# A change to a kernel

A Trainium2 kernel in raw Bass. Each change is traced through the code before it is run; then its result is given, and at the end why.

## The kernel

This version passes the check below. Parts that the changes do not touch are left out, as marked.

~~~python
import numpy as np
import concourse.bass as bass
from concourse import mybir
from contextlib import ExitStack, contextmanager
F32 = mybir.dt.float32
BF16 = mybir.dt.bfloat16
U32 = mybir.dt.uint32
F32R = mybir.dt.float32r
ALU = mybir.AluOpType
ACT = mybir.ActivationFunctionType
AX = mybir.AxisListType
B = 64
# ... lines 13 to 21 left out
NT = ROWS // 128
ET = (NPATCH + 2) // 2
NPAIR = (SEQ - 1) // 2
WT = NPAIR // 2
# ... lines 26 to 116 left out
def program(nc, xp, emb, txt, w_lin, w_qkv, w_out, b_out, cnt, ident_h, mask_h, rope_h,
# ... lines 118 to 129 left out
    with ctx:
        def sb(name, shape, dt=F32):
            return ctx.enter_context(nc.sbuf_tensor(name, shape, dt))
# ... lines 133 to 141 left out
        def sem(name):
            return ctx.enter_context(nc.semaphore(name))
        bank = [ctx.enter_context(nc.psum_tensor(f"bank{i}", [128, 512], F32)) for i in range(8)]
        @contextmanager
        def over():
            with ExitStack() as own:
                yield lambda name, shape, dt=F32: own.enter_context(nc.sbuf_tensor(name, shape, dt))
        with over() as own:
            w12 = [own(f"w12_{s}", [128, 2 * KC, FF])[:] for s in range(2)]
            w3s = [own(f"w3s{s}", [128, FC, D])[:] for s in range(2)]
        with over() as own:
            w12l = [own(f"w12l{s}", [128, 2 * KC, FF], F32R)[:] for s in range(2)]
            w3l = [own(f"w3l{s}", [128, FC, D], F32R)[:] for s in range(2)]
            w12h = [own(f"w12h{s}", [128, 2 * KC, FF], F32R)[:] for s in range(2)]
            w3h = [own(f"w3h{s}", [128, FC, D], F32R)[:] for s in range(2)]
            xmh, xml = (own(f"xm{n}", [128, KC * R], F32R)[:] for n in "hl")
            hTh, hTl = (own(f"hT{n}", [128, FC, R], F32R)[:] for n in "hl")
            m_cols = 4 * 3 * KC * FF + 2 * KC * R + 2 * FC * R
        mem = sb("mem", [128, 34880])
        ident = sb("ident", [128, 128])
# ... lines 162 to 201 left out
        h_sb = carve(ab, 128, NT, D)
# ... lines 203 to 238 left out
        l_tr, l_oT, l_mm, l_h1, l_mv, l_rs, l_u = (
            sem(n) for n in ("l_tr", "l_oT", "l_mm", "l_h1", "l_mv", "l_rs", "l_u"))
# ... lines 241 to 353 left out
        FIRST = [(ident[:], ident_h), (wl_sb[:], w_lin), (wqkv_sb[:], w_qkv)]
# ... lines 355 to 360 left out
        def _(sp):
# ... lines 362 to 377 left out
            sp.dma_start(h_sb[B:2 * B, 3:8, :], txt[B:2 * B, 0:5, :]).then_inc(a_txt, 16)
# ... lines 379 to 383 left out
            sp.dma_start(h_sb[B:2 * B, 8:LAST, :], txt[B:2 * B, 5:LAST - 3, :]).then_inc(a_text, 16)
            sp.dma_start(h_sb[:, LAST, :], txt[:, LAST - 3, :]).then_inc(a_text, 16)
            load_a(7)
            for j in range(WT):
# ... lines 388 to 402 left out
            for j in range(WT - 4, WT):
                store_l(j)
            sp.wait_ge(l_st[0], 32 * (WT // 2 + 1))
            sp.wait_ge(l_st[1], 32 * (WT // 2))
# ... lines 407 to 453 left out
            with pairs(sp, 2, WT - 1) as j:
                c_step(j, 0)
                c_step(j + 1, 1)
            c_step(WT - 1, 0)
# ... lines 458 to 480 left out
                             xs_d[bass.ds(at, rows), :].rearrange("(m p) n -> p m n", p=128)).then_inc(m_x[s], 16)
                sp.dma_start(b1s[s][:], b1[bass.ds(ex, 1), :, :].rearrange("o p c -> (o p) c")).then_inc(m_w[s], 16)
                sp.dma_start(b2s[s][:], b2[bass.ds(ex, 1), :, :].rearrange("o p c -> (o p) c")).then_inc(m_w[s], 16)
            def load_down(j, s):
                need(sp, m_yo, j - 1)
                apart(sp)
                ex = expert(j)
                sp.dma_start(w3s[s], w3[bass.ds(ex, 1), :, :].rearrange("o (c p) f -> (o p) c f", p=128))\
                  .then_inc(m_w3[s], 16)
                sp.dma_start(b3s[s][:], b3[bass.ds(ex, 1), :].partition_broadcast(128)
                             .rearrange("p o n -> p (o n)")).then_inc(m_b3[s], 16)
            def load_m(j, s, rows):
                sp.wait_ge(m_hT, FC * (j - 1))
                sp.wait_ge(m_meta, j - 1)
                apart(sp)
                load_x(j, s, rows)
                load_w12(j, s)
                load_down(j, s)
            sp.wait_ge(d_exp, 1)
            load_w12(0, 0)
            sp.wait_ge(s_zeroed, 16 * (1 + SPARE * R // 128 // ZR))
            sp.wait_ge(s_pad, 16 * E)
            for n, (lo, hi) in enumerate(GROUPS):
                sp.wait_ge(s_out[n], 32 * (hi - lo))
            def load_slot(p, k):
                j, s = slot(p, k)
                if isinstance(j, int) and j < 2:
                    if j == 1:
                        load_w12(j, s)
                    load_x(j, s, R)
                    load_down(j, s)
                else:
                    load_m(j, s, rows_in(k))
            each_slot(load_slot)
            for s in range(2):
                sp.wait_ge(o_st[s], sent_before(HALF, 0, s))
        @block.tensor
        def _(pe):
            psE = [bank[0][:, 0:D], bank[1][:, 0:D]]
            psT = [bank[2][:, 0:D], bank[3][:, 0:D]]
            psX2, psV, psL = ([bank[n][:, q * D:(q + 1) * D] for q in range(2)] for n in (2, 3, 1))
            psKV, psQ = [bank[4], bank[6]], [bank[5][:, 0:D], bank[7][:, 0:D]]
            def transposes(dst, src):
                for c in range(KC):
                    last = pe.transpose(dst[:, c * 128:(c + 1) * 128], src[:, c * 128:(c + 1) * 128], ident[:])
                return last
            def embed(n):
                s = n % 2
                ps = psE[embed_bank(n)]
                pe.wait_ge(a_xin[s], (n // 2 + 1) * 32)
                need(pe, a_h0, n if n > 8 else n - 1)
                for c in range(PC):
                    pe.matmul(ps, xin[s][:, c, :], wl_sb[:, c, :], start=(c == 0), stop=False)
                pe.matmul(ps, erow[s][:, 0:128], erow[s][:, 128:], start=False, stop=True).then_inc(a_emb, 1)
            def turns(*pair):
                need(pe, a_xnT, pair[0])
                for a in pair:
                    pe.wait_ge(a_xn, a + 1)
                    transposes(psX2[a % 2], xn[a % 2]).then_inc(a_tr, 1)
            def project(a):
                s = a % 2
                pe.wait_ge(a_xnT, a + 1)
                need(pe, a_qkv, a - 1)
                for dst, lo, hi in ((psQ[s], 0, D), (psKV[s], D, 3 * D)):
                    for c in range(KC):
                        last = pe.matmul(dst[:, 0:hi - lo], xnT[:, s, c * 128:(c + 1) * 128],
                                         wqkv_sb[:, c, lo:hi], start=(c == 0), stop=(c == KC - 1))
                last.then_inc(a_mm, 1)
            def gather(j):
                pe.wait_ge(w_av, j + 1)
                need(pe, l_oT, j)
                for q in range(2):
                    for c in range(KC):
                        for k in range(KV6 // 2):
                            last = pe.matmul(psV[q][:, c * 128:(c + 1) * 128], wval[:, q, k, c * 128:(c + 1) * 128],
                                             ident[:], start=(k == 0), stop=(k == KV6 // 2 - 1))
                last.then_inc(l_tr, 1)
            def l_project(j):
                need(pe, l_h1, 2 * j)
                edge = 0 if j == 0 else 2 if j == WT - 1 else 1
# ... lines 561 to 567 stand in the diff
                        last = pe.matmul(psL[q], oT[:, q, c * 128:(c + 1) * 128], wout_sb[:, c, :], start=False,
                                         stop=(c == KC - 1))
                last.then_inc(l_mm, 1)
            for n in range(3):
                embed(n)
            pe.wait_ge(s_qkvw, 16)
            turns(0, 1)
            project(0)
            project(1)
            embed(3)
            embed(4)
            turns(2, 3)
            project(2)
            project(3)
            turns(4)
            project(4)
            embed(5)
            embed(6)
            for j in range(WT + 2):
                if j == 2:
                    pe.wait_ge(s_const, 16 * len(CONSTS))
                    pe.wait_ge(s_bias, 2)
                new = [turn_of(i) for i in new_tiles(j, 4)]
                if new:
                    turns(*new)
                if j >= 2:
                    gather(j - 2)
                for a in new:
                    project(a)
                if j + 7 < len(EMB):
                    embed(j + 7)
                if j >= 2:
                    l_project(j - 2)
            pe.wait_ge(l_h1, NT - 1)
            pe.wait_ge(a_qkv, NT)
            pe.wait_ge(s_setup, 1)
            psA, psB, psX = bank[0], bank[1], bank[0]
            psO, psS, psP, psR = bank[2:4], bank[4:6], bank[6], bank[7]
            def x_turn(g, s):
                pe.wait_ge(b_in[s], ((g - s) // 2 + 1) * 16 if isinstance(g, int) else (g - s) * 8 + 16)
                need(pe, b_kb, g)
                for par in range(2):
                    for m in range(2):
                        o = par * 2 * SP_ + m * SP_
                        last = pe.transpose(psX[:, o:o + SP_], xg[s][:, m, par:D:2], ident[0:SP_, 0:SP_])
                last.then_inc(b_xt, 1)
            def project_a(g):
                pe.wait_ge(b_rope, g + 1)
                for c in range(KC):
                    last = pe.matmul(psA[:, 4 * SP_:6 * SP_], wk_sb[:, c, :], xr[:, c, :],
                                     start=(c == 0), stop=(c == KC - 1))
                last.then_inc(b_qa, 1)
            def project_b(g):
                need(pe, b_eb, g)
                for u in range(2):
                    for c in range(KC):
                        pe.matmul(psB[:, u * 2 * SP_:(u + 1) * 2 * SP_], wq_sb[:, c, u, :], xr[:, c, :],
                                  start=(c == 0), stop=(c == KC - 1))
                for m in range(2):
                    o = 4 * SP_ + m * 64
                    for c in range(KC):
                        last = pe.matmul(psB[0:SP_, o:o + 64], xr[:, c, m * SP_:(m + 1) * SP_], wv_sb[:, c, :],
                                         start=(c == 0), stop=(c == KC - 1))
                last.then_inc(b_qb, 1)
            def scores(g, s, u):
                n = 4 * g + u
                m = u // 2
                if u == 0:
                    pe.wait_ge(b_ea, g + 1)
                    pe.wait_ge(b_kb, g + 1)
                if u == 1:
                    pe.wait_ge(b_eb, g + 1)
                need(pe, b_p, n - 1)
                ps = psS[u % 2][:, 0:CW]
                pe.matmul(ps, ident_b[:], mask_b[:].rearrange("p g k -> p (g k)"),
                          start=True, stop=False, skip_group_check=True)
                pe.matmul(ps, qT[s][:, m, u % 2, :], kbd[s][:, m, :, 0:TM],
                          start=False, stop=True, skip_group_check=True).then_inc(b_s, 1)
            def p_turn(g, u):
                n = 4 * g + u
                pe.wait_ge(b_e, n + 1)
                need(pe, b_pt, n)
                for r in range(2):
                    last = pe.transpose(psP[:, r * 128:(r + 1) * 128],
                                        p_sb[u][:, 2 * r:2 * r + 2, :].rearrange("p g k -> p (g k)"), ident[:])
# ... lines 653 to 675 left out
            def tail_turn(r):
                pe.wait_ge(r_e, r + 1)
                for gr in range(G):
                    last = pe.transpose(psR[0:SP_, gr * 128:(gr + 1) * 128], p_r[:, gr, :], ident[:])
# ... lines 680 to 733 left out
            psXT = [bank[4][:, 0:D], bank[5][:, 0:D]]
            psG = [bank[6], bank[7]]
            def c_turn(i):
                j, q = i // 2, i % 2
                if q == 0:
                    pe.wait_ge(c_in[j % 2], 32 * (j // 2 + 1) if j < WT else 32 * (WT // 2) + 16)
# ... lines 740 to 797 left out
            psM = [bank[0], bank[1]]
            psH = [bank[2 + k] for k in range(4)]
            psY = [bank[6], bank[7]]
            def m_turn(p, k):
# ... lines 802 to 804 left out
                for c in range(KC):
                    for m in range(rows_in(k) // 128):
                        last = pe.transpose(psM[s][:, c * R + m * 128:c * R + (m + 1) * 128],
                                            xm[s][:, m, c * 128:(c + 1) * 128], ident[:])
# ... lines 809 to 828 left out
            def m_down(p, q):
                j, s = slot(p, q)
                need(pe, m_yo, j - 1)
                pe.wait_ge(m_w3lo, W3P * (j + 1))
                for m in range(rows_in(q) // 128):
                    parts = [(k, h, w) for k in range(FC) for h, w in ((hTh, w3h[s]), (hTh, w3l[s]), (hTl, w3h[s]))]
                    for n, (k, h, w) in enumerate(parts):
                        if m == 0 and n % 3 == 0:
                            pe.wait_ge(m_hl, FC * j + k + 1)
                        last = pe.matmul(psY[s][:, m * D:(m + 1) * D], h[:, k, m * 128:(m + 1) * 128],
                                         w[:, k, :], start=(n == 0), stop=(n == len(parts) - 1))
                last.then_inc(m_y, 1)
            m_turn(0, 0)
            def m_step(p, k):
                m_up(p, k)
                if k + 1 < SIX:
                    m_turn(p, k + 1)
                elif not (isinstance(p, int) and p == HALF - 1):
                    m_turn(p + 1, 0)
                m_down(p, k)
            each_slot(m_step)
        @block.scalar
        def _(act):
            psT = [bank[2][:, 0:D], bank[3][:, 0:D]]
            psE = [bank[0][:, 0:D], bank[1][:, 0:D]]
            def h0_out(n):
                act.wait_ge(a_emb, n + 1)
                e, ps = EMB[n], psE[embed_bank(n)]
                if e < 17:
                    act.copy(h_sb[0:B, 2 * e, :], ps[0:B, :])
                    last = act.copy(h_sb[0:B, 2 * e + 1, :], ps[B:2 * B, :])
                    if n == HALO:
                        last = act.copy(hh, ps)
                elif e == 17:
                    act.copy(h_sb[B:2 * B, 0, :], ps[0:B, :])
                    last = act.copy(h_sb[B:2 * B, 1, :], ps[B:2 * B, :])
                else:
                    last = act.copy(h_sb[B:2 * B, 2, :], ps[0:B, :])
                last.then_inc(a_h0, 1)
            def a_norm(a):
                s, i = a % 2, tile_of(a)
                act.wait_ge(a_rs, a + 1)
                need(act, a_tr, a - 1)
                act.activation(xn[s][:], hh if i is None else h_sb[:, i, :], ACT.Identity,
                               bias=r1[s][:, 2:3], scale=r1[s][:, 1:2]).then_inc(a_xn, 1)
            def l_norm(i, dst):
                s = norm_of(i) % 2
                act.wait_ge(l_rs, norm_of(i) + 1)
                act.activation(u_sb[:, i, :], h_sb[:, i, :], ACT.Identity, bias=lr[s][:, 4:5], scale=lr[s][:, 2:3])
                act.activation(dst, h_sb[:, i, :], ACT.Identity, bias=lr[s][:, 5:6], scale=lr[s][:, 3:4])\
                   .then_inc(l_u, 1)
            def l_norms(j):
                need(act, l_st[j % 2], (j // 2) * 32)
                for q in range(2):
                    l_norm(2 * j + q, usl[j % 2][:, q])
            def a_turned(*pair):
                act.wait_ge(a_tr, pair[-1] + 1)
                need(act, a_mm, pair[0])
                turned = bank[2][:, :].rearrange("p (s n) -> p s n", s=2)
                half_ = slice(0, 2) if len(pair) == 2 else slice(pair[0] % 2, pair[0] % 2 + 1)
                act.copy(xnT[:, half_, :], turned[:, half_, :]).then_inc(a_xnT, len(pair))
            def qkv_out(a):
                s, i = a % 2, tile_of(a)
                ps = bank[4 + 2 * s]
                act.wait_ge(a_mm, a + 1)
                if i is None:
                    act.copy(kv[B:2 * B, 0, :], ps[0:B, :])
                    act.copy(kv[B:2 * B, 1, :], ps[B:2 * B, :]).then_inc(a_qkv, 1)
                    return
                need(act, w_qk, i // 2 - 1)
                act.copy(qs[i // 2 % 2][:, i % 2, :], bank[5 + 2 * s][:, 0:D])
                if i < 2:
                    act.copy(later[0:B, i, :], ps[B:2 * B, :])
                need(act, w_av, (i - 8) // 2 + 1 if i >= SLOTS else 0)
                act.copy(kv[:, (i + 2) % SLOTS, :], ps[:, :]).then_inc(a_qkv, 1)
            def w_exp_tile(j):
                act.wait_ge(w_sub, j + 1)
                e = ew[:].rearrange("p w q k -> p (w q k)")
                act.activation(e, e, ACT.Exp, scale=float(D) ** -0.5).then_inc(w_exp, 1)
            def l_turned(j):
# ... lines 909 to 917 stand in the diff
            a_norm(0)
            a_norm(1)
            a_turned(0, 1)
            a_norm(2)
            qkv_out(0)
            qkv_out(1)
            h0_out(3)
            h0_out(4)
            a_norm(3)
            a_turned(2, 3)
            a_norm(4)
            a_turned(4)
            qkv_out(2)
            qkv_out(3)
            qkv_out(4)
            h0_out(5)
            h0_out(6)
            a_norm(5)
            a_norm(6)
            for j in range(WT + 4):
                if new_tiles(j, 4):
                    a_turned(*(turn_of(i) for i in new_tiles(j, 4)))
                if 2 <= j < WT + 2:
                    l_turned(j - 2)
                if j == 0:
                    act.wait_ge(s_const, 16 * len(CONSTS))
                    act.copy(bout_h[:], bout_sb[:])
                    act.copy(cnt_r[:], cnt_sb[:]).then_inc(s_bias, 1)
                for n, i in enumerate(new_tiles(j, 4)):
                    if n == 1:
                        w_exp_tile(j)
                    qkv_out(turn_of(i))
                if j < WT and not new_tiles(j, 4):
                    w_exp_tile(j)
                if j == 3:
                    l_norm(LAST, hh)
                if j >= 4:
                    l_norms(j - 4)
                if j == WT - 2:
                    act.wait_ge(w_av, WT - 3)
                    for n in range(2):
                        last = act.copy(kv[0:B, (LAST + n + 2) % SLOTS, :], later[0:B, n, :])
                    last.then_inc(w_edge, 1)
                if j + 7 < len(EMB):
# ... lines 962 to 969 stand in the diff
                    rows = slice(i * TM, (i + 1) * TM)
                    q = psB[rows, u * 2 * SP_:(u + 1) * 2 * SP_].rearrange("p (m t) -> p m t", m=2)
                    act.copy(qT[s][rows, :, u, i * TM:(i + 1) * TM], q[:, :, 0:TM])
                    last = act.copy(qt[s][rows, :, i, u * TR:(u + 1) * TR], q[:, :, TM:SP_])
                return last
            def evac_a(g, s):
                act.wait_ge(b_qb, g + 1)
                q_out(s, 0).then_inc(b_ea, 1)
            def evac_b(g, s, q):
                need(act, b_pv, 4 * (g - 1))
                q_out(s, 1)
                for m in range(2):
                    o = 4 * SP_ + m * 64
                    v = psB[0:SP_, o:o + 64].rearrange("p (g d) -> p g d", g=G)
                    for h in range(2):
                        act.copy(vbd[s][h * TM:(h + 1) * TM, m, :, h * VW:h * VW + HD], v[0:TM, h:G:2, :])
                    last = act.copy(vt[:, q, m, :, 0:HD], v)
                last.then_inc(b_eb, 1)
            def b_exp(g, u):
                n = 4 * g + u
                act.wait_ge(b_p, n + 1)
                p = p_sb[u][:].rearrange("p g k -> p (g k)")
                act.activation(p, p, ACT.Exp, scale=float(HD) ** -0.5).then_inc(b_e, 1)
            def b_pT(g, u):
                n = 4 * g + u
                act.wait_ge(b_t, n + 1)
                need(act, b_pv, n - 1)
                act.copy(pT[u % 2][:].rearrange("p r q -> p (r q)"), psP[:, 0:CW]).then_inc(b_pt, 1)
            def tail_exp(r):
                act.wait_ge(r_p, r + 1)
                p = p_r[:].rearrange("p g k -> p (g k)")
                act.activation(p, p, ACT.Exp, scale=float(HD) ** -0.5).then_inc(r_e, 1)
            def tail_pT(r):
                act.wait_ge(r_t, r + 1)
                need(act, r_pv, r)
                act.copy(pT_r[:].rearrange("p g q -> p (g q)"), psR[0:SP_, :]).then_inc(r_pt, 1)
            def b_group(g, r, k):
                s, odd = k % 2, k % 2 == 1
                n = g if isinstance(g, int) else 2
                if n >= NGRP:
                    return
                b_exp(g, 1)
                b_exp(g, 2)
                if n < NGRP - 1:
                    evac_a(g + 1, 1 - s)
                b_pT(g, 0)
                if n < NGRP - 1:
                    if odd:
                        need(act, r_pv, r + k // 2)
                    evac_b(g + 1, 1 - s, (k + 1) % 4)
                if odd:
                    tail_exp(r + k // 2)
                b_pT(g, 1)
                b_exp(g, 3)
                if odd:
                    tail_pT(r + k // 2)
                b_pT(g, 2)
                if n < NGRP - 1:
                    b_exp(g + 1, 0)
                b_pT(g, 3)
            act.wait_ge(s_setup, 1)
            evac_a(0, 0)
            evac_b(0, 0, 0)
            b_exp(0, 0)
            quads(act, b_group)
            b_group(NGRP, NGRP // 2, 0)
            psXT = [bank[4][:, 0:D], bank[5][:, 0:D]]
            def c_aTe(i):
                act.wait_ge(c_tr, i + 1)
                need(act, c_mm, i - 1)
                act.copy(aT[i % 2][:], psT[i % 2]).then_inc(c_aT, 1)
            def c_x2Te(i):
                act.wait_ge(c_xtr, i + 1)
                need(act, c_rt, i - 1)
                act.copy(x2T[i % 2][:], psXT[i % 2]).then_inc(c_x2T, 1)
            def c_copy(i):
                act.wait_ge(c_x2, i + 1)
                act.copy(img[:, ring(i), 1, 0:D], img[:, ring(i), 0, 0:D]).then_inc(c_img, 1)
            def c_square(i):
                act.wait_ge(c_h2, i + 1)
# ... lines 1050 to 1057 left out
            def numbers(n):
                lo, hi = GROUPS[n]
                act.wait_ge(g_sl, n + 1)
                act.copy(slot_u[:, :, lo:hi], slot_f[:, :, lo:hi]).then_inc(g_idx, 1)
# ... lines 1062 to 1082 left out
            psM = [bank[0], bank[1]]
            def m_silu(p, q, k):
# ... lines 1085 to 1090 left out
                act.activation(sil[k % 2][:, 0:rows], bank[2 + k % 4][:, 0:rows], ACT.Silu, bias=b1s[s][:, k:k + 1])\
                   .then_inc(m_sil, 1)
            def m_hhigh(p, q, k):
# ... lines 1094 to 1097 left out
                act.copy(hTh[:, k, 0:rows], hT[k % 2][:, 0:rows]).then_inc(m_hh, 1)
            def m_in(p, q):
# ... lines 1100 to 1102 left out
                act.copy(high, turned).then_inc(m_xh, 1)
            def w12_high(j, s, p):
# ... lines 1105 to 1107 left out
                act.copy(w12h[s][:, :, cols], w12[s][:, :, cols]).then_inc(m_whi, 1)
            def w3_high(j, s, p):
# ... lines 1110 to 1112 left out
                act.copy(w3h[s][:, rows, :], w3s[s][:, rows, :]).then_inc(m_w3hi, 1)
# ... lines 1114 to 1145 left out
        def _(pool):
# ... lines 1147 to 1152 left out
            def a_scale(a):
# ... lines 1154 to 1157 left out
                ca(nc.gpsimd.tensor_scalar(r1[s][:, 0:1], mv[s][:, 1:2], 1e-5, None, ALU.add))
# ... lines 1159 to 1164 left out
            def l_scale(i):
# ... lines 1166 to 1170 left out
                nc.gpsimd.tensor_scalar(lr[s][:, 0:1], lmv[s][:, 1:2], 1e-5, None, ALU.add)
                cl(nc.gpsimd.tensor_scalar(lr[s][:, 1:2], lmv[s][:, 1:2], 1.0 + 1e-6, 1e-11, ALU.mult, ALU.add))
# ... lines 1173 to 1177 left out
            def w_weights(j):
# ... lines 1179 to 1181 left out
                edge = E + 120 + (0 if j == 0 else 4 if j == WT - 1 else 2)
# ... lines 1183 to 1189 left out
                g.tensor_tensor(dst[:, :, 2:4], ew[:, 0, :, 2:4], ew[:, 1, :, 0:2], ALU.add).then_inc(w_wt, 1)
            for j in range(WT + 3):
# ... lines 1192 to 1194 left out
                for i in new_tiles(j, 6):
                    a_scale(turn_of(i))
                if j < WT:
                    w_weights(j)
                if j == 2:
                    l_scale(LAST)
                if j >= 3:
                    l_scale(2 * (j - 3))
                    l_scale(2 * (j - 3) + 1)
            pool.wait_ge(s_zeroed, 16 * (1 + SPARE * R // 128 // ZR))
            def scale(n):
                lo, hi = GROUPS[n]
                pool.wait_ge(c_sq, hi)
                nc.gpsimd.tensor_scalar(mse[:, lo:hi], ms[:, lo:hi], 1e-6, None, ALU.add).then_inc(g_ms, 1)
                pool.wait_ge(g_ms, n + 1)
                nc.gpsimd.tensor_tensor(rms[:, lo:hi], mse[:, lo:hi], half[:, 0:1].to_broadcast([128, hi - lo]),
                                        ALU.pow).then_inc(g_r, 1)
            scale(0)
            for n, (lo, hi) in enumerate(GROUPS):
                pool.wait_ge(g_meta, n + 1)
                pool.wait_ge(g_idx, n + 1)
                for i in range(lo, hi):
                    if i == max(lo, hi - 4) and n + 1 < len(GROUPS):
                        scale(n + 1)
                    pool.wait_ge(c_img, i + 1)
                    for k in range(2):
                        nc.gpsimd.indirect_dma_start(
                            out=xs_d[:, :], out_offset=bass.IndirectOffsetOnAxis(ap=slot_u[:, k, i:i + 1], axis=0),
                            in_=img[:, ring(i), k, :], in_offset=None).then_inc(s_out[n], 16)
            stored(pool, c_st, 0, NT)
            def m_rows(p, k):
                j, s = slot(p, k)
                parts = rows_in(k) // 128
                pool.wait_ge(m_x[s], (j - s) * 8 + 16)
                need(pool, m_sc, j - 1)
                need(pool, o_st[s], sent_before(p, k, s))
                apart(pool)
                for m in range(parts):
                    nc.gpsimd.tensor_copy(idm[s][m][:], xm[s][:, m, XC - 1:XC])
                nc.gpsimd.tensor_copy(wm[s][:, 0:parts], xm[s][:, 0:parts, D]).then_inc(m_meta, 1)
            def m_add(p, k):
                j, s = slot(p, k)
                pool.wait_ge(m_sc, j + 1)
                pool.wait_ge(m_meta, j + 1)
                need(pool, o_st[1 - s], sent_before(p, k, 1 - s))
                apart(pool)
                for m in range(rows_in(k) // 128):
                    nc.gpsimd.indirect_dma_start(
                        out=out_f[:, :], out_offset=bass.IndirectOffsetOnAxis(ap=idm[s][m][:], axis=0),
                        in_=ym[s][:, m], in_offset=None, compute_op=ALU.add).then_inc(o_st[s], 16)
            m_rows(0, 0)
            def m_step(p, k):
                if k + 1 < SIX:
                    m_rows(p, k + 1)
                elif not (isinstance(p, int) and p == HALF - 1):
                    m_rows(p + 1, 0)
                m_add(p, k)
            each_slot(m_step)
        @block.vector
        def _(dve):
            v = nc.vector
            psE = [bank[0][:, 0:D], bank[1][:, 0:D]]
            ca = Chain(dve, a_ch, 1)
            def a_stats(a):
                s, i = a % 2, tile_of(a)
                dve.wait_ge(a_h0, embeds_before(i))
                if i is not None and i >= 3:
                    dve.wait_ge(a_txt, 16)
                if i is not None and i >= 8:
                    dve.wait_ge(a_text, 32)
                ca.tile(a)
                ca(v.bn_stats(st[s][:], hh if i is None else h_sb[:, i, :]))
                need(dve, a_rs, a - 1)
                v.bn_aggr(mv[s][:], st[s][:]).then_inc(a_mv, 1)
            cl = Chain(dve, l_ch, 1)
            def l_stats(i):
                n = norm_of(i)
                s = n % 2
                cl.tile(n)
                cl(v.bn_stats(lst[s][:], h_sb[:, i, :]))
# ... lines 1275 to 1280 stand in the diff
            cv = Chain(dve, w_cv, 1)
            def w_scores(j):
                cw.tile(j)
                if j == 0:
                    dve.wait_ge(s_ring, 1)
                if j == WT - 1:
                    dve.wait_ge(w_edge, 1)
                dve.wait_ge(a_qkv, turn_of(min(2 * j + 3, LAST - 1)) + 1)
                for lo, hi, first in pieces(j):
                    shape = [128, 2, hi - lo, D]
                    last = v.tensor_tensor(prod[:, :, lo:hi, :], qs[j % 2].unsqueeze(2).to_broadcast(shape),
                                           kv[:, first:first + hi - lo, 0:D].unsqueeze(1).to_broadcast(shape), ALU.mult)
                last.then_inc(w_qk, 1)
                dve.wait_ge(w_qk, j + 1)
                cw(v.tensor_reduce(sc[:].rearrange("p q h k -> p q k h"),
                                   prod.rearrange("p q k (h d) -> p q k h d", h=H), AX.X, ALU.add))
                need(dve, w_wt, j)
                win = bass.AP(sc[:].tensor, sc[:].offset, [list(sc[:].ap[0]), [2, 2], [KV6, 32], [1, 4]])
                cw(v.tensor_reduce(smax[:], win, AX.X, ALU.max))
                v.tensor_tensor(ew[:], win, smax[:].unsqueeze(3).to_broadcast([128, 2, 32, 4]), ALU.subtract)\
                 .then_inc(w_sub, 1)
            def w_sums(j):
                dve.wait_ge(w_exp, j + 1)
                cw(v.tensor_reduce(esum[:], ew[:], AX.X, ALU.add))
                cw(v.reciprocal(erec[:], esum[:]))
                dve.sem_inc(w_rec, 1)
            def w_values(j):
                cv.tile(j)
                dve.wait_ge(w_wt, j + 1)
                need(dve, l_tr, j)
                for q in range(2):
                    for lo, hi, first in pieces(j):
                        weight = w6[j % 2][:, q * H:(q + 1) * H, lo:hi].rearrange("p h k -> p k h").unsqueeze(3)
                        last = v.tensor_tensor(wval[:, q, lo:hi, :].rearrange("p k (h d) -> p k h d", h=H),
                                               kv[:, first:first + hi - lo, D:2 * D]
                                               .rearrange("p k (h d) -> p k h d", h=H),
                                               weight.to_broadcast([128, hi - lo, H, HD]), ALU.mult)
                cv(last)
                v.tensor_tensor(wval[:, :, 0:3, :], wval[:, :, 0:3, :], wval[:, :, 3:6, :], ALU.add).then_inc(w_av, 1)
            for a in range(7):
                a_stats(a)
            dve.wait_ge(s_const, 16 * len(CONSTS))
            for j in range(WT + 3):
                if j < WT:
                    w_scores(j)
                for i in new_tiles(j, 6):
                    a_stats(turn_of(i))
                if j == 2:
                    dve.wait_ge(a_text, 32)
                    l_stats(LAST)
                if j >= 3:
                    l_ready(2 * (j - 3))
                    l_ready(2 * (j - 3) + 1)
                if j < WT:
                    w_sums(j)
                if 1 <= j <= WT:
                    w_values(j - 1)
                if j == 0:
                    dve.wait_ge(s_bias, 1)
                    v.tensor_tensor(bout_l[:], bout_sb[:], bout_h[:].bitcast(F32), ALU.subtract).then_inc(s_bias, 1)
            v.memset(vt[:].rearrange("p k m g d -> p (k m g d)"), 1.0)
            for s in range(2):
                v.memset(qT[s][:], 0.0)
                v.memset(qt[s][:], 0.0)
                for h in range(2):
                    half_rows = slice(h * TM, (h + 1) * TM)
                    v.memset(vbd[s][half_rows, :, :, h * VW:(h + 1) * VW], 1.0)
                    v.memset(vbd[s][half_rows, :, :, (1 - h) * VW:(2 - h) * VW], 0.0)
            for g in range(G):
                v.tensor_copy(mask_b[:, g, :], mask_f[:, 0:TM])
                v.tensor_copy(mask_r[:, g, :], mask_f[:, TM:TM + SP_])
            v.tensor_copy(ident_b[:], ident[:])
            for c in range(KC):
                v.tensor_scalar(rwn_sb[:, c, :], rw_sb[:, c, :], n2c_sb[:, c:c + 1], None, ALU.mult)
            v.tensor_copy(tri_b[:], route_f[:, 0:128])
            v.tensor_copy(ones_b[:], route_f[:, 128:256])
            for n in range(2):
                v.tensor_scalar(rope_e[:, n, :], rope_sb[:, n, :], n1w_sb[:, 0:1], None, ALU.mult)
            v.tensor_scalar(rope_o[:, 0, :], rope_sb[:, 1, :], n1w_sb[:, 1:2], -1.0, ALU.mult, ALU.mult)
            v.tensor_scalar(rope_o[:, 1, :], rope_sb[:, 0, :], n1w_sb[:, 1:2], None, ALU.mult)
            dve.drain().then_inc(s_setup, 1)
            dve.wait_ge(s_setup, 1)
            psX, psO, psS, psR = bank[0], bank[2:4], bank[4:6], bank[7]
            cr = Chain(dve, b_ch, 2)
            def b_rotate(g, s):
# ... lines 1366 to 1374 left out
                v.tensor_tensor(xr[:], ra[:], rb_[:], ALU.add).then_inc(b_rope, 1)
# ... lines 1376 to 1417 left out
            def b_keys(g, s):
# ... lines 1419 to 1421 left out
                keys = bank[0][:, 4 * SP_:6 * SP_].rearrange("p (m t) -> p m t", m=2).unsqueeze(2).to_broadcast(shape)
# ... lines 1423 to 1456 left out
            psG = [bank[6], bank[7]]
            cd = Chain(dve, d_ch, 200)
            cd.tile(0)
            def c_h(i):
# ... lines 1461 to 1465 left out
                v.tensor_tensor(img[:, ring(i), 0, 0:D], psE[i % 2], u_sb[:, i, :], ALU.add).then_inc(c_h2, 1)
            def c_result(i):
# ... lines 1468 to 1470 left out
                v.tensor_tensor(resc[s][:], img[:, ring(i), 0, 0:D], h_sb[:, i, :], ALU.add).then_inc(c_res, 1)
# ... lines 1472 to 1477 left out
            def choose(n, k):
# ... lines 1479 to 1481 left out
                if k == 0:
# ... lines 1483 to 1486 left out
                    cd(v.tensor_tensor(lg[:, lo:hi, :], lg[:, lo:hi, :], rb_sb[:].unsqueeze(1).to_broadcast(shape),
                                       ALU.add))
# ... lines 1489 to 1495 left out
                if k == 0:
                    cd(v.scalar_tensor_tensor(lg[:, lo:hi, :], oh[:, 0, lo:hi, :], -3.0e38, lg[:, lo:hi, :],
                                              ALU.mult, ALU.add))
                else:
                    v.tensor_tensor(om_b[:, lo:hi, :], oh[:, 0, lo:hi, :], oh[:, 1, lo:hi, :], ALU.add)\
# ... lines 1501 to 1503 left out
            def place(n):
# ... lines 1505 to 1507 left out
                cd(v.tensor_tensor(slotv[:, lo:hi, :],
                                   psG[n % 2][:, 128:128 + (hi - lo) * E].rearrange("p (t e) -> p t e", e=E),
                                   expc[:, 0:E].unsqueeze(1).to_broadcast(shape), ALU.add))
                cd(v.tensor_tensor(oh[:, :, lo:hi, :], oh[:, :, lo:hi, :],
                                   slotv[:, lo:hi, :].unsqueeze(1).to_broadcast([128, 2, hi - lo, E]), ALU.mult))
                v.tensor_reduce(slot_f[:, :, lo:hi], oh[:, :, lo:hi, :], AX.X, ALU.add).then_inc(g_sl, 1)
            def total(n):
# ... lines 1515 to 1517 left out
                cd(v.tensor_reduce(dst[:], om_b[:, lo:hi, :].rearrange("p t e -> p e t"), AX.X, ALU.add))
                if n:
                    dve.wait_ge(g_pre, n + 1)
                    cd(v.tensor_tensor(count[:], count[:], acc_f[:], ALU.add))
                v.tensor_copy(acc_b[:], count[:]).then_inc(g_acc, 1)
            def weigh(n):
# ... lines 1524 to 1526 left out
                cd(v.tensor_scalar(wsum[:, lo:hi], tdiff[:, lo:hi], 1.0, None, ALU.add))
# ... lines 1528 to 1562 left out
            v.tensor_tensor(spare_u[:], count[0:1, :], expc[0:1, 0:E], ALU.add).then_inc(d_pad, 1)
# ... lines 1564 to 1567 left out
            cd(v.tensor_reduce(ntile[:], cmp[:], AX.X, ALU.add))
# ... lines 1569 to 1571 left out
            cd(v.tensor_tensor_scan(tend[:, 0, :], ones, pairs_e, 0.0, ALU.mult, ALU.add))
            cd(v.tensor_tensor_scan(tend[:, 1, :], ones, single[:], 0.0, ALU.mult, ALU.add))
            cd(v.tensor_scalar(jump[:], pairs_e, -float(R), float(CAP), ALU.mult, ALU.add))
# ... lines 1575 to 1578 left out
            cd(v.tensor_reduce(eidx[:], ecmp[:], AX.X, ALU.add))
            cd(v.tensor_scalar(eidx[:], eidx[:], float(E - 1), None, ALU.min))
            cd(v.tensor_tensor(ecmp[:], ecmp[:], jump[:].unsqueeze(1).to_broadcast(shape), ALU.mult))
            cd(v.tensor_reduce(erow_f[:], ecmp[:], AX.X, ALU.add))
            cd(v.scalar_tensor_tensor(erow_f[:], place_no[:, 0:FULL + EXTRA], float(R), erow_f[:], ALU.mult, ALU.add))
            cd(v.scalar_tensor_tensor(cand[:, 0, 0:E], pairs_e, float(R), expc[0:1, 0:E], ALU.mult, ALU.add))
# ... lines 1585 to 1588 left out
            cd(v.tensor_scalar(eighth[:, 1:2], cand[:, 0, E - 1:E], -float(E * CAP), None, ALU.add))
            cd(v.tensor_tensor(eighth[:, 2:3], eighth[:, 0:1], eighth[:, 1:2], ALU.mult))
            v.scalar_tensor_tensor(row_u[:, :, 0:SIX - 1], first_free[:].rearrange("p (a b) -> p a b", a=HALF),
                                   eighth[:, 2:3], erow_f[:, 0:FULL].rearrange("p (a b) -> p a b", a=HALF),
                                   ALU.mult, ALU.add)
# ... lines 1594 to 1597 left out
            v.scalar_tensor_tensor(over_row, half_no, float(R // 2), erow_f[:, FULL:].unsqueeze(2).to_broadcast(extra),
                                   ALU.mult, ALU.add)
            v.tensor_copy(over_ex, eidx[:, FULL:].unsqueeze(2).to_broadcast(extra))
            v.tensor_scalar(cand[:, 2, E:], place_no[:, 0:2 * EXTRA], total_s, None, ALU.add)
# ... lines 1602 to 1605 left out
            cd(v.tensor_scalar(cand[:, 0, :], cand[:, 0, :], -float(E * CAP), None, ALU.add))
# ... lines 1607 to 1613 left out
            cd(v.tensor_reduce(hsum[:], hval[:], AX.X, ALU.add))
            v.tensor_scalar(row_u[:, :, SIX - 1], hsum[:, 0, :], float(E * CAP), None, ALU.add)
            v.tensor_copy(eidx_u[:, :, SIX - 1], hsum[:, 1, :]).then_inc(d_exp, 1)
            psM = [bank[0], bank[1]]
# ... lines 1618 to 1633 left out
            def m_hidden(p, q, k):
# ... lines 1635 to 1638 left out
                v.scalar_tensor_tensor(hT[k % 2][:, 0:rows], bank[2 + k % 4][:, R:R + rows], b2s[s][:, k:k + 1],
                                       sil[k % 2][:, 0:rows], ALU.add, ALU.mult).then_inc(m_hT, 1)
# ... lines 1641 to 1644 left out
            def m_yout(p, q):
# ... lines 1646 to 1650 left out
                v.tensor_tensor(ym[s][:, 0:parts], bank[6 + s][:, 0:parts * D].rearrange("p (m n) -> p m n", m=parts),
                                b3s[s][:].unsqueeze(1).to_broadcast([128, parts, D]), ALU.add).then_inc(m_yo, 1)
# ... lines 1653 to 1755 left out
~~~

## The check

Each version is built for the chip and then run in the instruction-level simulator with its race detector on. The run must end, and the outputs must be finite and agree with the reference within bounds. A version can fail by a data race, a semaphore race, a deadlock, NaN or inf, wrong values, a read of memory that it has not written, or a refusal by the build. The simulator fills memory that was never written with NaN and refuses most reads of bytes that still belong to an earlier tile. The race detector takes semaphore waits and drains, with what follows from them, as order. Queue order serves between TensorE's matmuls and transposes, except in the row-tile case below; on another engine it does not order a compute instruction's write after an earlier compute instruction's read, whatever the distance. It also counts as data races, when nothing orders them, two engines on one PSUM bank and 32-partition quadrant, reads included; two matmuls from different row tiles of one tiling mode into one bank and quadrant; and two Pool instructions in which different Q7 cores both read or both write the same 16 partitions, the cores being counted from each operand's start partition. A wait on an engine's compute instruction covers its earlier compute instructions. Most reads of SBUF or PSUM bytes last written under another tensor's name are refused, padding included.

## Change 1, to the kernel above

~~~diff
--- before.py
+++ after.py
@@ -561,7 +561,6 @@
                 for q in range(2):
                     for n, row in enumerate((bout_h, bout_l)):
                         pe.matmul(psL[q], cnt_r[:, edge, :], row[:], start=(n == 0), stop=False)
-                    pe.matmul(psL[q], ident[:], h_sb[:, 2 * j + q, :], start=False, stop=False)
                     if q == 0:
                         pe.wait_ge(l_oT, j + 1)
                     for c in range(KC):
@@ -909,9 +908,6 @@
                 act.wait_ge(l_tr, j + 1)
                 need(act, l_mm, j)
                 act.copy(oT[:].rearrange("p q n -> p (q n)"), bank[3][:, :]).then_inc(l_oT, 1)
-            def h1_out(j):
-                act.wait_ge(l_mm, j + 1)
-                act.copy(h_sb[:, 2 * j:2 * j + 2, :].rearrange("p q n -> p (q n)"), bank[1][:, :]).then_inc(l_h1, 2)
             h0_out(0)
             h0_out(1)
             h0_out(2)
@@ -962,8 +958,6 @@
                     h0_out(j + 7)
                 for i in new_tiles(j, 6):
                     a_norm(turn_of(i))
-                if 2 <= j < WT + 2:
-                    h1_out(j - 2)
             psA, psB, psP, psR = bank[0], bank[1], bank[6], bank[7]
             def q_out(s, u):
                 for i in range(2):
@@ -1275,6 +1269,10 @@
                 need(dve, l_rs, n - 1)
                 v.bn_aggr(lmv[s][:], lst[s][:]).then_inc(l_mv, 1)
             def l_ready(i):
+                if i % 2 == 0:
+                    dve.wait_ge(l_mm, i // 2 + 1)
+                    own = h_sb[:, i:i + 2, :].rearrange("p q n -> p (q n)")
+                    v.tensor_tensor(own, bank[1][:, :], own, ALU.add).then_inc(l_h1, 2)
                 dve.wait_ge(l_h1, i // 2 * 2 + 2)
                 l_stats(i)
             cw = Chain(dve, w_ch, 4)
~~~

### Trace

1. Hunks in order.
   - PE `l_project`: the identity matmul that added `h_sb[:, 2*j+q, :]` into `psL[q]` (bank 1) goes.
   - ACT: `h1_out` goes (wait `l_mm`, copy bank 1 to `h_sb`, inc `l_h1` by 2), and so does its call at the end of the loop body.
   - DVE `l_ready(i)`: for even i it waits `l_mm >= i//2+1`, adds bank 1 to `h_sb[:, i:i+2, :]` in place and incs `l_h1` by 2.

2. Accumulation. Does `psL[q]` still open and close properly? The bias pair starts with `start=(n == 0)`, and the last oT matmul has `stop=(c == KC - 1)`. The start for q=1 clears the bank's written bits, but group q=0 is finished by then and its data stays. h is added once, on DVE.

3. Operands. `own` flattens two adjacent tiles into [128, 2*D], matching bank 1's 512 fp32 as the removed copy did. One input is PSUM, the other SBUF, the output fp32 SBUF. The Trainium skill's VectorE limit is one PSUM tensor input, which is met. Exact overlap of input and output in a two-source fp32 op is elementwise, and no 2-port mode applies.

4. Counts. Pair 0 sets `l_h1` to 2, pair 1 to 4, pair WT-1 to 2*WT. Both calls for a pair wait for `i // 2 * 2 + 2`, so i=0 and i=1 wait for 2. PE's final wait is `NT - 1`, the total that the old increments also had to reach. All printed increments are now on DVE, so there is no mixed producer.

5. Bank 1. Can PE overwrite it during the DVE read? `need(pe, l_h1, 2 * j)` before `l_project(j)` requires pair j-1's add to be complete. After the loop `pe.wait_ge(l_h1, NT - 1)` precedes the use of bank 1 as `psB`. For pair 0, earlier ACT reads of bank 1 come from embeds. PE iteration 2 runs `embed(9)`, which needs `a_h0` at 9, so `h0_out(7)` and `h0_out(8)` are complete. The body of `embed_bank` is left out, but the switch to `n if n > 8` fits a single bank 0 from then on. No conflict appears.

6. Write over `h_sb` tile i. Earlier accesses are ACT's `h0_out`, text DMAs, DVE's first `bn_stats` and ACT's `a_norm`. DVE queue order would not order its write after its own earlier read. However, `bn_stats` leads to `a_mv`, the pool's `a_rs`, `a_norm`, `a_xn`, PE's `turns`, then `l_mm`, on which DVE waits. DMA tiles were awaited by `a_txt`/`a_text` in `a_stats`. Every older access is ordered.

7. Reads after the write. `bn_stats` waits for `l_h1`. ACT's `l_norm` waits on `l_rs`, which comes through the pool from `l_mv`, later than the add. Phase C's DVE reads are later than those waits.

8. Deadlock? PE iteration j, `l_project(j-2)`, now needs pair j-3, added in DVE iteration j, after `w_scores(j)` and `a_stats(new_tiles(j, 6))`.
   - j=3: the add of pair 0 needs `l_mm` 1, from PE iteration 2. There `l_project(0)` needs zero; `s_bias` 2 comes from DVE j=0, and `w_av` 1 from DVE j=1.
   - `w_scores(j)` needs tile 2j+3, projected in PE iteration j-1.
   - Could `a_stats` in iteration j need an embed after `l_project(j-2)`? ACT ran `a_norm` for the same tiles right after `h0_out(j+7)` in the same iteration, so no later embed can be needed; PE issues `embed(j+7)` before `l_project(j-2)`.
   - ACT reaches `h0_out(j+7)` past `w_exp_tile(j)` (DVE `w_scores(j)`, already earlier) and `l_norms(j-4)` (DVE and pool iteration j-1).
   - Last: DVE j=WT+2 waits `l_mm` WT, from PE iteration WT+1, whose `l_h1` need 2*(WT-1) was met in DVE j=WT+1. No cycle closes.

9. Waits lost with `h1_out`. Does ACT lean on its `l_mm` wait? `l_turned` keeps `need(act, l_mm, j)` for oT. Does PE lean on `l_h1` covering ACT? Bank 0's last `h0_out` and banks 4 to 7 are covered by `a_qkv >= NT`; bank 3 by `l_oT`, bank 2 by `a_xnT`. DVE's later memsets formerly followed ACT's `l_norms(WT-3)` through `l_h1`, but `l_norms(WT-2)` and `(WT-1)` came after the last `h1_out`, so that edge never covered those two. SP and pool waits in left-out lines cannot be checked here.

10. Weighing. The arithmetic, counts and operands hold. The riskiest access is the DVE read of bank 1 with its in-place `h_sb` write, closed by `dve.wait_ge(l_mm, i // 2 + 1)` before and `need(pe, l_h1, 2 * j)` after. The tighter PE-DVE loop advances at every trip traced. The forecast is a pass, with a small remainder for hidden waits that relied on ACT signalling `l_h1`.

Verdict before the run: it passes the check (chance of passing: 87 in 100).

### Result

The version passed the check. It also gave the right result on a Trainium2 chip.

## Why change 1 passed

A near version deadlocked:

~~~text
DeadlockException: Deadlock detected!
simulate(): machine quiescent with 8 timeline(s) still parked — deadlock:
  Core 0: DVE waits for an instruction of its own.
  The program has branches, so an instruction said to be still to come may never run.
  Core 0: DVE is stuck at I-19177 (BNStats, kernel.py:1268): l_h1 (Sem137) is 2 and must be >= 3. DVE I-19218 (TensorTensor, kernel.py:1275) would add 2, but comes 25 instructions after this wait, on the same engine; 15 more instructions would add to it.
[cut]
~~~

From that version to this one:

~~~diff
--- before.py
+++ after.py
@@ -1274,5 +1274,5 @@
                     own = h_sb[:, i:i + 2, :].rearrange("p q n -> p (q n)")
                     v.tensor_tensor(own, bank[1][:, :], own, ALU.add).then_inc(l_h1, 2)
-                dve.wait_ge(l_h1, i + 2)
+                dve.wait_ge(l_h1, i // 2 * 2 + 2)
                 l_stats(i)
             cw = Chain(dve, w_ch, 4)
~~~

The easiest place to break is the producer and consumer of `l_h1` now sharing the in-order DVE queue. `l_ready` runs for both tiles of a pair, but only the even call adds 2, so a wait above the pair's total can never be met by a later DVE instruction.

The kept line is `dve.wait_ge(l_h1, i // 2 * 2 + 2)`: 2 for i=0 and i=1, 4 for i=2 and i=3. Each value is reached by an add already issued. It also orders `bn_stats` after the in-place write.

The near version's `i + 2` asks 2 at i=0 but 3 at i=1. Its message says exactly that: `l_h1` is 2 and must be >= 3 at the BNStats, and the TensorTensor that would add 2 comes 25 instructions later on the same engine. The code's counts and the message decide this.

Around the add, `dve.wait_ge(l_mm, i // 2 + 1)` puts the bank 1 read after PE's writes, and `need(pe, l_h1, 2 * j)` holds the next pair's matmuls until the add is done.

The trace in hindsight. The forecast was right. Step 4 decides it: it computes a wait of 2 for both i=0 and i=1, the very count the near version misses, and sees that all printed increments are on DVE. Steps 5, 6 and 8 close bank 1, the in-place write and the PE-DVE loop.

Step 5 guesses at `embed_bank`, whose body is left out. Step 8 takes what `new_tiles` returns from unprinted code, and step 4 takes `NT - 1` as the old total though `NT`'s inputs are not printed. Step 9 leaves hidden SP and pool waits open; the pass settles that doubt for the simulator's check, and the chip run gave the right result.

To carry over. When a semaphore's increments move onto the engine that also waits on it, compute each wait for every index, odd ones included, and confirm that the increments issued before it already reach the value.
